# A change to a kernel

A Trainium2 kernel in raw Bass. Each change is traced through the code before it is run; then its result is given, and at the end why.

## The inputs

From the reference program:

~~~python
kernel_name = 'mk_vit_tower_cls_d1_tok_img1024_r4_862ef4'
~~~

The reference program's inputs, by name, type and shape:

~~~text
x: float32 [16, 3, 128, 128]
cls_tok: float32 [1, 1, 256]
L0_tok_W: float32 [256, 768]
L0_tok_b: float32 [256]
L0_attn_qkv_w: float32 [256, 768]
L0_attn_qkv_b: float32 [768]
L0_attn_out_w: float32 [256, 256]
L0_attn_out_b: float32 [256]
L0_attn_g_attn: float32 [256]
L0_attn_b_attn: float32 [256]
L0_attn_g1: float32 [256]
L0_attn_b1: float32 [256]
L0_attn_g2: float32 [256]
L0_attn_b2: float32 [256]
L0_attn_w_ctx: float32 [256, 256]
L0_attn_w_x: float32 [256, 256]
L0_attn_b_inl: float32 [256]
L0_attn_ff_w1: float32 [256, 1024]
L0_attn_ff_b1: float32 [1024]
L0_attn_ff_w2: float32 [1024, 256]
L0_attn_ff_b2: float32 [256]
L0_ffn_gate_w: float32 [8, 256]
L0_ffn_gate_b: float32 [8]
L0_ffn_w1: float32 [8, 256, 1024]
L0_ffn_b1: float32 [8, 1024]
L0_ffn_w2: float32 [8, 1024, 256]
L0_ffn_b2: float32 [8, 256]
~~~

## The kernel

This version passes the check below. Parts that the changes do not touch are left out, as marked.

~~~python
from contextlib import ExitStack
import concourse.bass as bass
from concourse import mybir
F32 = mybir.dt.float32
BF16 = mybir.dt.bfloat16
I32 = mybir.dt.int32
ALU = mybir.AluOpType
ACT = mybir.ActivationFunctionType
AX_X = mybir.AxisListType.X
P = 128
IMG = 16
PATCHES = 64
SEQ = PATCHES + 1
TOK = IMG * SEQ
D = 256
KD = D // P
KPATCH = 768 // P
NCH = 4
CI = IMG // NCH
CT = CI * SEQ
CP = CI * PATCHES
H = 16
HD = D // H
HG = H // KD
HB = 4
FF = 1024
KF = FF // P
ITERS = 8
DT = 0.1
EPS = 1e-5
E = 8
EH = 1024
KE = EH // P
WE = KD * EH + KE * D
NT = -(-TOK // P)
LAST = TOK - (NT - 1) * P
TP = NT * P
SLOT_TILES = (2 * TOK + E * (P - 1)) // P
ROW = D + 2
XR = 4
NEG = -3.0e38
VEC = (("tok_b", KD), ("cls", KD), ("g_attn", KD), ("b_attn", KD), ("g1", KD), ("b1", KD), ("g2", KD), ("b2", KD),
       ("b_inl", KD), ("qk_b", 2 * KD), ("out_b", KD), ("ff_b1", KF), ("ff_b2", KD), ("moe_b1", E * KE))
NVEC = sum(n for _, n in VEC)
# ... lines 45 to 60 left out
def vit_block(nc, patches, tok_w, qkv_w, out_w, ctx_w, x_w, ff1_w, ff2_w, moe_w, gate_w, vec, v_b, gate_b, moe_b2,
              out):
    slots = nc.dram_tensor("slots", (SLOT_TILES * P, ROW), F32, kind="Internal").ap()
    acc = nc.dram_tensor("acc", (TOK + P, D), F32, kind="Internal").ap()
    with ExitStack() as ctx:
        def sb(name, shape, dt=F32):
            return ctx.enter_context(nc.sbuf_tensor(name, shape, dt))
        def sem(name):
            return ctx.enter_context(nc.semaphore(name))
        def carve(flat, at, *dims):
            n = 1
            for d in dims:
                n *= d
            names = "abcd"[:len(dims)]
            view = flat[:, at:at + n].rearrange(f"p ({' '.join(names)}) -> p {' '.join(names)}",
                                                **dict(zip(names, dims)))
            return view, at + n
        W = sb("W", [P, E * WE])
        at = (E - 1) * WE
        wtok, at = carve(W, at, KPATCH, D)
        wqkv, at = carve(W, at, KD, 3 * D)
        wout, at = carve(W, at, KD, D)
        wctx, at = carve(W, at, KD, D)
        at = (E - 2) * WE
        wff1, at = carve(W, at, KD, FF)
        wff2, at = carve(W, at, KF, D)
        wx = sb("wx", [P, KD, D])
        wxd = sb("wxd", [P, KD, D])
        gate_t = sb("gate_t", [P, KD, E])
        vecs = sb("vecs", [P, NVEC])
        vec_at, at = {}, 0
        for name, n in VEC:
            vec_at[name] = at
            at += n
        def vcol(name, m=0, n=1):
            return vecs[:, vec_at[name] + m:vec_at[name] + m + n]
        vb_rows = sb("vb_rows", [P, D])
# ... lines 98 to 100 left out
        nT = sb("nT", [P, KD, TP])
        arena = sb("arena", [P, 4 * KD * TOK])
        x0T, _ = carve(arena, 0, KD, TOK)
        xsT, _ = carve(arena, KD * TOK, KD, TOK)
        eT, _ = carve(arena, 2 * KD * TOK, KD, TOK)
        rT, _ = carve(arena, 3 * KD * TOK, KD, TOK)
# ... lines 107 to 111 left out
        kx = [carve(arena, (2 * KD + i) * TOK, KD, HG, SEQ)[0] for i in range(2)]
# ... lines 113 to 122 left out
        sh, va = [], []
        for i in range(2):
            view, at = carve(arena, at, HG, SEQ)
            sh.append(view)
        for i in range(2):
            view, at = carve(arena, at, H, HD + 1)
            va.append(view)
        att, at = carve(arena, at, H, HD)
        assert at <= 2 * KD * TOK
        xi = sb("xi", [P, 2, KD, SEQ])
        qk = sb("qk", [P, 2, 2 * KD, SEQ])
        ffb_buf = qk[:, :, :, :].rearrange("p a b s -> p (a b s)").rearrange("p (k t) -> p k t", k=KD)
        mx = sb("mx", [P, 2, HG])
        rc = sb("rc", [P, H])
        at = 0
        rows, at = carve(arena, at, 2, NT * ROW)
        rows = [rows[:, k, :].rearrange("p (t n) -> p t n", t=NT) for k in range(2)]
        xin, at = carve(arena, at, XR, ROW)
        xt, at = carve(arena, at, 2, KD, P)
        hid, at = carve(arena, at, KE, P)
# ... lines 143 to 156 left out
        before = sb("before", [P, E, E])
# ... lines 158 to 164 left out
        empty = sb("empty", [P, ROW])
# ... lines 166 to 183 left out
        PS = ctx.enter_context(nc.psum_tensor("PS", [P, 8, 512], F32))
        S = {n: sem(n) for n in (
# ... lines 186 to 202 left out
        def chunk(c):
            return slice(c * CT, (c + 1) * CT)
        def over_k(ap, n):
            return ap.unsqueeze(1).broadcast_to([P, KD, n])
        def attention_steps(eng, step):
            step(0, 0)
            with eng.Fori(0, IMG // CI - 1) as c:
                for j in range(CI):
                    step(c * CI + (1 + j), (1 + j) % 2)
            for i in range(IMG - 3, IMG):
                step(i, i % 2)
        def expert_steps(eng, step):
            for i in range(2):
                step(i, i, 0)
            with eng.Fori(0, SLOT_TILES // XR - 1) as r:
                for j in range(XR):
                    step(r * XR + (2 + j), (2 + j) % XR, r + (2 + j) // XR)
            for i in range(SLOT_TILES - 2, SLOT_TILES):
                step(i, i % XR, i // XR)
        block = ctx.enter_context(nc.Block())
        @block.sync
        def _(sp):
            sp.dma_start(wtok, tok_w).then_inc(S["l_tok"], 16)
            for c in range(2):
                sp.dma_start(pt[c % 2], patches[c]).then_inc(S[f"l_pt{c}"], 16)
            sp.dma_start(vecs[:, :], vec).then_inc(S["l_vec"], 16)
            sp.dma_start(wqkv, qkv_w).then_inc(S["l_qkv"], 16)
            sp.dma_start(vb_rows[:, :], v_b.broadcast_to([P, D])).then_inc(S["l_rows"], 16)
            sp.dma_start(gb_rows[:, :], gate_b.broadcast_to([P, E])).then_inc(S["l_rows"], 16)
            sp.dma_start(b2_rows[:, :], moe_b2).then_inc(S["l_rows"], 16)
            sp.dma_start(gate_t[:, :, :], gate_w).then_inc(S["l_rows"], 16)
            for c in range(2, NCH):
                sp.wait_ge(S["tok"], c - 1)
                sp.dma_start(pt[c % 2], patches[c]).then_inc(S[f"l_pt{c}"], 16)
            sp.dma_start(wout, out_w).then_inc(S["l_mid"], 16)
            sp.dma_start(wctx, ctx_w).then_inc(S["l_mid"], 16)
            sp.dma_start(wx[:, :, :], x_w).then_inc(S["l_mid"], 16)
            sp.dma_start(wff1, ff1_w).then_inc(S["l_ff1"], 16)
            sp.dma_start(wff2, ff2_w).then_inc(S["l_ff2"], 16)
            for e in range(E - 2):
                sp.dma_start(W[:, e * WE:(e + 1) * WE], moe_w[e]).then_inc(S["l_moe"], 16)
            sp.wait_ge(S["z"], NCH)
            sp.dma_start(W[:, (E - 1) * WE:E * WE], moe_w[E - 1]).then_inc(S["l_moe_late"], 16)
            sp.wait_ge(S["f2"], KD * NCH)
            sp.dma_start(W[:, (E - 2) * WE:(E - 1) * WE], moe_w[E - 2]).then_inc(S["l_moe_late"], 16)
            for t in range(NT):
                n = P if t < NT - 1 else LAST
                sp.wait_ge(S["hrowev"], t + 1)
                sp.dma_start(acc[t * P:t * P + n, :], hrow[0:n, t % 2, :]).then_inc(S[f"acc_set{t % 2}"], 16)
            sp.wait_ge(S["scattered"], 16 * 2 * NT)
            def load_tile(i, ring):
                if not isinstance(i, int) or i >= XR:
                    sp.wait_ge(S["acc_add"], 16 * (i - (XR - 1)))
                sp.dma_start(xin[:, ring, :], slots[bass.ds(i * P, P), :]).then_inc(S[f"xin{ring}"], 16)
            for i in range(XR):
                load_tile(i, i)
            with sp.Fori(1, SLOT_TILES // XR) as r:
                for j in range(XR):
                    load_tile(r * XR + j, j)
            sp.wait_ge(S["acc_add"], 16 * SLOT_TILES)
            sp.dma_start(out, acc[0:TOK, :]).then_inc(S["out_done"], 16)
            sp.wait_ge(S["out_done"], 16)
        @block.gpsimd
        def _(pool):
            done = [0]
            def link(ins):
                done[0] += 1
                ins.then_inc(S["c_pool"], 1)
                pool.wait_ge(S["c_pool"], done[0])
# ... lines 272 to 291 left out
            pool.iota(iw[:, NT:2 * NT], pattern=[[P, NT]], base=0, channel_multiplier=1)
            pool.iota(iw[:, 2 * NT:2 * NT + SLOT_TILES], pattern=[[1, SLOT_TILES]], base=0, channel_multiplier=0)
            pool.iota(iw[:, 2 * NT + SLOT_TILES:], pattern=[[-1, E]], base=E,
                      channel_multiplier=0).then_inc(S["c_int"], 1)
            for t in range(SLOT_TILES):
                pool.dma_start(slots[t * P:(t + 1) * P, :], empty[:, :]).then_inc(S["slots_empty"], 16)
            pool.dma_start(acc[TOK:TOK + P, :], empty[:, 0:D]).then_inc(S["acc_dummies"], 16)
            def image_in(n, par):
                pool.wait_ge(S["xn"], n + 1)
                if not isinstance(n, int) or n >= 2:
                    pool.wait_ge(S["v"], n - 1)
                pool.tensor_copy(xi[:, par, :, :], nT[:, :, bass.ds(n * SEQ, SEQ)]).then_inc(S["xi"], 1)
            def keys_out(n, par):
                pool.wait_ge(S["qkev"], n + 1)
                if not isinstance(n, int) or n >= 2:
                    pool.wait_ge(S["scores"], 2 * n - 2)
                pool.tensor_tensor(kx[par][:, 1, :, :],
                                   qk[:, par, 2 * KD - 1, :].unsqueeze(1).broadcast_to([P, HG, SEQ]),
                                   head_of[:, :].unsqueeze(2).broadcast_to([P, HG, SEQ]),
                                   ALU.mult).then_inc(S["kx1"], 1)
            pool.wait_ge(S["tok"], NCH)
            image_in(0, 0)
            image_in(1, 1)
            keys_out(0, 0)
            def step(i, par):
                if not isinstance(i, int) or i + 2 < IMG:
                    image_in(i + 2, par)
                if not isinstance(i, int) or i + 1 < IMG:
                    keys_out(i + 1, 1 - par)
            attention_steps(pool, step)
            def r_of(n, c):
                pool.wait_ge(S["p9"], n)
                pool.wait_ge(S["xs"], n)
                pool.tensor_tensor(rT[:, :, chunk(c)], pe[:, c % 2, :, :], xsT[:, :, chunk(c)],
                                   ALU.subtract).then_inc(S["r"], 1)
            for c in range(NCH):
                r_of(c + 1, c)
            with pool.Fori(1, ITERS) as t:
                for c in range(NCH):
                    r_of(t * NCH + (c + 1), c)
            pool.wait_ge(S["slots_empty"], 16 * SLOT_TILES)
            pool.wait_ge(S["slot_no"], 1)
            for k in range(2):
                pool.wait_ge(S["row_ends"], 1)
# ... lines 336 to 346 left out
            pool.wait_ge(S["acc_set1"], 16 * (NT // 2))
            pool.wait_ge(S["acc_dummies"], 16)
            for i in range(SLOT_TILES):
                pool.wait_ge(S["yev"], i + 1)
# ... lines 351 to 358 left out
        def _(pe_):
            mm = pe_.matmul
            def norm_mean(n, c):
                pe_.wait_ge(n.ready, n.per_chunk * (c + 1))
                if c >= len(n.mean_banks):
                    pe_.wait_ge(n.centered, c - len(n.mean_banks) + 1)
                bank = n.mean_banks[c % len(n.mean_banks)]
                for k in range(KD):
                    last = mm(PS[:, bank, 0:CT], mean_m[:, :], n.source[:, k, chunk(c)], start=k == 0,
                              stop=k == KD - 1)
                last.then_inc(n.mean, 1)
            def norm_var(n, c):
                pe_.wait_ge(n.squared, c + 1)
                if c >= len(n.var_banks):
                    pe_.wait_ge(n.var_used, c - len(n.var_banks) + 1)
                bank = n.var_banks[c % len(n.var_banks)]
                for k in range(KD):
                    last = mm(PS[:, bank, 0:CT], mean_m[:, :], sq[:, c % 2, k, :], start=k == 0, stop=k == KD - 1)
                last.then_inc(n.var, 1)
            pe_.wait_ge(S["l_tok"], 16)
            pe_.wait_ge(S["c_dve"], 1)
            def embed(c):
                pe_.wait_ge(S[f"l_pt{c}"], 16)
                if c >= 2:
                    pe_.wait_ge(S["h"], c - 1)
                for m in range(KD):
                    for k in range(KPATCH):
                        last = mm(PS[:, 2 * (c % 2) + m, 0:CP], wtok[:, k, m * P:(m + 1) * P], pt[c % 2][:, k, :],
                                  start=k == 0, stop=k == KPATCH - 1)
                last.then_inc(S["tok"], 1)
# ... lines 389 to 394 left out
                if 0 <= s - 2 < NCH:
                    norm_var(n0, s - 2)
            QK_BANK, V_BANK, T_BANK = 6, 7, 4
            def queries_keys(n, par):
                pe_.wait_ge(S["xi"], n + 1)
                if not isinstance(n, int) or n >= 1:
                    pe_.wait_ge(S["qkev"], n)
                for m in range(2 * KD):
                    for k in range(KD):
                        last = mm(PS[:, QK_BANK, m * SEQ:(m + 1) * SEQ], wqkv[:, k, m * P:(m + 1) * P],
                                  xi[:, par, k, :], start=k == 0, stop=k == KD - 1)
                last.then_inc(S["qk"], 1)
            def values(n, par):
                if not isinstance(n, int) or n >= 2:
                    pe_.wait_ge(S["att"], n - 1)
                for k in range(KD):
                    last = mm(PS[0:SEQ, V_BANK, 0:D], xi[:, par, k, :], wqkv[:, k, 2 * D:3 * D], start=k == 0,
                              stop=k == KD - 1)
                last.then_inc(S["v"], 1)
            def scores(n, par, g):
                pe_.wait_ge(S["kx0"] if g == 0 else S["kx1"], n + 1)
                if not isinstance(n, int) or n >= 1:
                    pe_.wait_ge(S["sh"], 2 * n + g - 1)
                for b in range(2):
                    bank = PS[0:SEQ, 2 * g + b, 0:HB * SEQ]
                    mm(bank, identb[0:SEQ, 0:SEQ], maskb[0:SEQ, :, :].rearrange("p h s -> p (h s)"), start=True,
                       stop=False)
                    last = mm(bank, qk[:, par, g, :],
                              kx[par][:, g, HB * b:HB * b + HB, :].rearrange("p h s -> p (h s)"), start=False,
                              stop=True)
                last.then_inc(S["scores"], 1)
            def transposes(n, g):
                pe_.wait_ge(S["ex"], 2 * n + g + 1)
                if g == 1 or not isinstance(n, int) or n >= 1:
                    pe_.wait_ge(S["pT"], 2 * n + g)
                if g == 0 and (not isinstance(n, int) or n >= 1):
                    pe_.wait_ge(S["attn"], n)
                for h in range(HG):
                    last = pe_.transpose(PS[0:SEQ, T_BANK + h // HB, (h % HB) * SEQ:(h % HB + 1) * SEQ],
                                         ex[g][0:SEQ, h, :], ident[0:SEQ, 0:SEQ])
                last.then_inc(S["T"], 1)
            def weighted(n, par, g, last_image):
                pe_.wait_ge(S["pT"], 2 * n + g + 1)
                pe_.wait_ge(S["vev"], n + 1 if last_image else n + 2)
                for h in range(HG):
                    a = (g * HG + h) * (HD + 1)
                    last = mm(PS[0:SEQ, V_BANK, a:a + HD + 1],
                              pT[g][0:SEQ, h // HB, (h % HB) * SEQ:(h % HB + 1) * SEQ],
                              va[par][0:SEQ, g * HG + h, :], start=True, stop=True)
                last.then_inc(S["PV"], 1)
            def output_transposed(n):
                pe_.wait_ge(S["att"], n + 1)
                pe_.wait_ge(S["pT"], 2 * n + 2)
                for m in range(KD):
                    a = HB * SEQ + m * SEQ
                    last = pe_.transpose(PS[:, T_BANK + 1, a:a + SEQ],
                                         att[0:SEQ, m * HG:(m + 1) * HG, :].rearrange("p h d -> p (h d)"),
                                         ident[0:SEQ, 0:SEQ])
                last.then_inc(S["aT"], 1)
            pe_.wait_ge(S["l_qkv"], 16)
            pe_.wait_ge(n0.centered, NCH)
            pe_.wait_ge(S["v2"], NCH)
            queries_keys(0, 0)
            values(0, 0)
            for g in range(KD):
                scores(0, 0, g)
            def step(i, par):
                more = not isinstance(i, int) or i + 1 < IMG
                if more:
                    queries_keys(i + 1, 1 - par)
                if not isinstance(i, int) or i > 0:
                    output_transposed(i - 1)
                if more:
                    if isinstance(i, int) and i == 0:
                        pe_.wait_ge(S["vev"], 1)
                    values(i + 1, 1 - par)
                for g in range(KD):
                    transposes(i, g)
                    if more:
                        scores(i + 1, 1 - par, g)
                    weighted(i, par, g, not more)
            attention_steps(pe_, step)
            output_transposed(IMG - 1)
            def project(c):
                pe_.wait_ge(S["attn"], CI * (c + 1))
                if c >= 1:
                    pe_.wait_ge(S["ctx"], c)
                for m in range(KD):
                    for k in range(KD):
                        last = mm(PS[:, 4 + m, 0:CT], wout[:, k, m * P:(m + 1) * P], nT[:, k, chunk(c)],
                                  start=k == 0, stop=k == KD - 1)
                last.then_inc(S["o"], 1)
            def drive(c, w, rhs, begin):
                for m in range(KD):
                    for k in range(KD):
                        last = mm(PS[:, 2 * c + m, 0:CT], w[:, k, m * P:(m + 1) * P], rhs[:, k, chunk(c)],
                                  start=begin and k == 0, stop=not begin and k == KD - 1, skip_group_check=True)
                return last
            def context(c):
                pe_.wait_ge(S["ctx"], c + 1)
                drive(c, wctx, nT, True).then_inc(S["z"], 1)
            pe_.wait_ge(S["l_mid"], 16 * 3)
            pe_.wait_ge(S["attn"], IMG)
            pe_.wait_ge(S["sh"], 2 * IMG)
            project(0)
            project(1)
# ... lines 501 to 517 left out
            for c in range(NCH):
                pe_.wait_ge(n1.done, c + 1)
                drive(c, wx, xsT, False).then_inc(S["z"], 1)
            pe_.wait_ge(S["wxd"], 1)
            with pe_.Fori(0, ITERS - 1) as t:
                for c in range(NCH):
                    pe_.wait_ge(S["e"], t * NCH + (c + 1))
                    drive(c, wxd, eT, False).then_inc(S["z"], 1)
            def ff_in(c, m):
                i = c * KF + m
                if m == 0:
                    pe_.wait_ge(n2.done, c + 1)
                if i >= 2:
                    pe_.wait_ge(S["fh"], i - 1)
                for k in range(KD):
                    last = mm(PS[:, 4 + i % 2, 0:CT], wff1[:, k, m * P:(m + 1) * P], xsT[:, k, chunk(c)],
                              start=k == 0, stop=k == KD - 1)
                last.then_inc(S["f1"], 1)
            def ff_out(c, m):
                if m == 0:
                    pe_.wait_ge(S["fh"], KF * (c + 1))
                if c >= 1:
                    pe_.wait_ge(S["ffb"], KD * (c - 1) + m + 1)
                for k in range(KF):
                    last = mm(PS[:, 6 + m, 0:CT], wff2[:, k, m * P:(m + 1) * P], fh[c % 2][:, k, :], start=k == 0,
                              stop=k == KF - 1)
                last.then_inc(S["f2"], 1)
# ... lines 545 to 571 left out
            def route_tile(t):
                pe_.wait_ge(n3.done, min((t * P + P - 1) // CT + 1, NCH))
                for k in range(KD):
                    last = mm(PS[:, 4, t * E:(t + 1) * E], nT[:, k, t * P:(t + 1) * P], gate_t[:, k, :],
                              start=k == 0, stop=k == KD - 1)
                last.then_inc(S["logit"], 1)
            def row_tile(t):
                if t >= 3:
                    pe_.wait_ge(S["rowev"], t - 2)
                for k in range(KD):
                    last = pe_.transpose(PS[:, 5 + t % 3, k * P:(k + 1) * P], nT[:, k, t * P:(t + 1) * P],
                                         ident[:, :])
                last.then_inc(S["rowT"], 1)
# ... lines 585 to 604 left out
            mm(PS[:, 0, 0:NT * E], below[:, :], mem, start=True, stop=True)
            mm(PS[:, 1, 0:NT * E], ones[:, :], mem, start=True, stop=True).then_inc(S["cum"], 1)
            pe_.wait_ge(S["gates"], 1)
            for t in range(NT):
# ... lines 609 to 624 left out
            def input_tile(i, ring, lap):
                pe_.wait_ge(S[f"xin{ring}"], 16 * (lap + 1))
                if not isinstance(i, int) or i >= 1:
                    pe_.wait_ge(S["xtev"], i)
                for k in range(KD):
                    last = pe_.transpose(PS[:, 5, k * P:(k + 1) * P], xin[:, ring, k * P:(k + 1) * P], ident[:, :])
                last.then_inc(S["xt"], 1)
            def expert_of(i):
                return pe_.value_load(tile_expert[0:1, bass.ds(i, 1)], min_val=0, max_val=E - 1)
            def layer1(i, ring):
                w = expert_of(i) * WE
                pe_.wait_ge(S["xtev"], i + 1)
                if not isinstance(i, int) or i >= 1:
                    pe_.wait_ge(S["zev"], i)
                for h in range(EH // 512):
                    for k in range(KD):
                        last = mm(PS[:, h, :], xt[:, ring % 2, k, :], W[:, bass.ds(w + (k * EH + h * 512), 512)],
                                  start=k == 0, stop=k == KD - 1)
                last.then_inc(S["l1"], 1)
            def hidden_transposed(i):
                pe_.wait_ge(S["zev"], i + 1)
                if not isinstance(i, int) or i >= 1:
                    pe_.wait_ge(S["hrelu"], i)
                for m in range(KE):
                    last = pe_.transpose(PS[:, 2 + m // 4, (m % 4) * P:(m % 4 + 1) * P], zs[:, m * P:(m + 1) * P],
                                         ident[:, :])
                last.then_inc(S["hid"], 1)
            def layer2(i):
                w = expert_of(i) * WE
                pe_.wait_ge(S["hrelu"], i + 1)
                if not isinstance(i, int) or i >= 1:
                    pe_.wait_ge(S["yev"], i)
                for m in range(KE):
                    last = mm(PS[:, 4, 0:D], hid[:, m, :], W[:, bass.ds(w + (KD * EH + m * D), D)],
                              start=m == 0, stop=m == KE - 1)
                last.then_inc(S["l2"], 1)
            pe_.wait_ge(S["l_moe"], 16 * (E - 2))
            pe_.wait_ge(S["l_moe_late"], 16 * 2)
            pe_.wait_ge(S["tile_expert"], 1)
# ... lines 664 to 666 left out
            def expert_step(i, ring, lap):
                hidden_transposed(i)
                if not isinstance(i, int) or i + 1 < SLOT_TILES:
                    layer1(i + 1, (ring + 1) % XR)
                if not isinstance(i, int) or i + 2 < SLOT_TILES:
                    input_tile(i + 2, (ring + 2) % XR, lap + (ring + 2) // XR)
                layer2(i)
            expert_steps(pe_, expert_step)
        @block.scalar
        def _(act):
            f = act.activation
            def norm_square(n, c):
                act.wait_ge(n.centered, c + 1)
                f(sq[:, c % 2, :, :], xc[:, c % 2, :, :], ACT.Square).then_inc(n.squared, 1)
            def norm_rstd(n, c):
                act.wait_ge(n.var, c + 1)
                if c >= 2:
                    act.wait_ge(n.done, c - 1)
                f(rs[:, c % 2, :], PS[:, n.var_banks[c % len(n.var_banks)], 0:CT], ACT.Ln,
                  bias=eps[:, 0:1]).then_inc(n.logged, 1)
                act.wait_ge(n.logged, c + 1)
                f(rs[:, c % 2, :], rs[:, c % 2, :], ACT.Exp, scale=-0.5).then_inc(n.rstd, 1)
            act.wait_ge(S["l_vec"], 16)
            act.wait_ge(S["c_dve"], 1)
            for s in range(NCH + 2):
                if s < NCH:
# ... lines 693 to 707 left out
            def probabilities(n, g):
                act.wait_ge(S["sh"], 2 * n + g + 1)
                if not isinstance(n, int) or n >= 1:
                    act.wait_ge(S["T"], 2 * n + g - 1)
                f(ex[g][0:SEQ, :, :], sh[g][0:SEQ, :, :], ACT.Exp, scale=float(HD) ** -0.5).then_inc(S["ex"], 1)
            def copy_transposed(n, g):
                act.wait_ge(S["T"], 2 * n + g + 1)
                if not isinstance(n, int) or n >= 1:
                    act.wait_ge(S["PV"], 2 * n + g - 1)
                f(pT[g][0:SEQ, :, :], PS[0:SEQ, 4:6, 0:HB * SEQ], ACT.Copy).then_inc(S["pT"], 1)
            def copy_output(n):
                act.wait_ge(S["aT"], n + 1)
                f(nT[:, :, bass.ds(n * SEQ, SEQ)],
                  PS[:, 5, HB * SEQ:(HB + KD) * SEQ].rearrange("p (k s) -> p k s", k=KD), ACT.Copy
                  ).then_inc(S["attn"], 1)
            for g in range(KD):
                probabilities(0, g)
            def step(i, par):
                if not isinstance(i, int) or i > 0:
                    copy_output(i - 1)
                for g in range(KD):
                    copy_transposed(i, g)
                    if not isinstance(i, int) or i + 1 < IMG:
                        probabilities(i + 1, g)
            attention_steps(act, step)
            copy_output(IMG - 1)
            def project_out(c):
                act.wait_ge(S["o"], c + 1)
                for m in range(KD):
                    last = f(nT[:, m, chunk(c)], PS[:, 4 + m, 0:CT], ACT.Identity, bias=vcol("out_b", m))
                last.then_inc(S["ctx"], 1)
# ... lines 739 to 750 left out
            def tanh(n, c, first):
                act.wait_ge(S["z"], n + NCH)
                if first and c < 2:
                    act.wait_ge(n1.done, NCH)
                else:
                    act.wait_ge(S["e"], n - 2)
                for m in range(KD):
                    last = f(u[:, c % 2, m, :], PS[:, 2 * c + m, 0:CT], ACT.Tanh, bias=vcol("b_inl", m))
                last.then_inc(S["u"], 1)
            def decay(n, c, first):
                act.wait_ge(S["e"], n)
                if not (first and c < 2):
                    act.wait_ge(S["r"], n - 2)
                f(pe[:, c % 2, :, :], eT[:, :, chunk(c)], ACT.Copy, scale=1.0 - DT).then_inc(S["p9"], 1)
            def iteration(n, first):
                for c in range(NCH):
                    tanh(n + (c + 1), c, first)
                    if c >= 1:
                        decay(n + c, c - 1, first)
                decay(n + NCH, NCH - 1, first)
            iteration(0, True)
            with act.Fori(1, ITERS) as t:
                iteration(t * NCH, False)
            norm_square(n2, 0)
            norm_square(n2, 1)
            norm_rstd(n2, 0)
            norm_square(n2, 2)
# ... lines 778 to 781 left out
            def gelu(c, m):
                i = c * KF + m
                act.wait_ge(S["f1"], i + 1)
                if c >= 2 and m == 0:
                    act.wait_ge(S["f2"], KD * (c - 1))
                f(fh[c % 2][:, m, :], PS[:, 4 + i % 2, 0:CT], ACT.Gelu, bias=vcol("ff_b1", m)).then_inc(S["fh"], 1)
            def ff_bias(c):
                for m in range(KD):
                    act.wait_ge(S["f2"], KD * c + m + 1)
                    if c >= 1 and m == 0:
                        act.wait_ge(S["x3"], c)
                    f(ffb_buf[:, m, :], PS[:, 6 + m, 0:CT], ACT.Identity, bias=vcol("ff_b2", m)
                      ).then_inc(S["ffb"], 1)
# ... lines 795 to 798 left out
            for c in range(2, NCH):
                for m in range(KF):
                    gelu(c, m)
                    if m == KF - 2:
                        norm_square(n3, c - 2)
                norm_rstd(n3, c - 2)
                ff_bias(c - 1)
            norm_square(n3, 2)
            norm_rstd(n3, 2)
# ... lines 808 to 831 left out
            def relu(i, ring, lap):
                e = act.value_load(tile_expert[0:1, bass.ds(i, 1)], min_val=0, max_val=E - 1)
                f(b1t[:, ring % 2, :], vecs[:, bass.ds(e * KE + vec_at["moe_b1"], KE)], ACT.Copy
                  ).then_inc(S["b1t"], 1)
                act.wait_ge(S["b1t"], i + 1)
                act.wait_ge(S["hid"], i + 1)
                if not isinstance(i, int) or i > 0:
                    act.wait_ge(S["l2"], i)
                for m in range(KE):
                    last = f(hid[:, m, :], PS[:, 2 + m // 4, (m % 4) * P:(m % 4 + 1) * P], ACT.Relu,
                             bias=b1t[:, ring % 2, m:m + 1])
                last.then_inc(S["hrelu"], 1)
# ... lines 844 to 846 left out
        def _(dve):
# ... lines 848 to 856 left out
            def norm_center(n, c):
                dve.wait_ge(n.mean, c + 1)
                tt(xc[:, c % 2, :, :], n.source[:, :, chunk(c)],
                   over_k(PS[:, n.mean_banks[c % len(n.mean_banks)], 0:CT], CT), ALU.subtract
                   ).then_inc(n.centered, 1)
            def norm_out(n, c, dst, affine=None):
                dve.wait_ge(n.rstd, c + 1)
                ins = tt(dst[:, :, chunk(c)], xc[:, c % 2, :, :], over_k(rs[:, c % 2, :], CT), ALU.mult)
                if affine is None:
                    ins.then_inc(n.done, 1)
                    return
                ins.then_inc(n.scaled, 1)
                dve.wait_ge(n.scaled, c + 1)
                for m in range(KD):
                    ins = ts(dst[:, m, chunk(c)], dst[:, m, chunk(c)], vcol(affine[0], m), vcol(affine[1], m),
                             ALU.mult, ALU.add)
                ins.then_inc(n.done, 1)
            for s in range(1, NCH + 2):
                if s - 1 < NCH:
                    norm_center(n0, s - 1)
                if s == 1:
# ... lines 878 to 880 left out
                    dve.wait_ge(S["c_dve"], 2)
                    ts(valid[:, :], token_no, float(TOK), None, ALU.is_lt).then_inc(S["c_dve"], 1)
                if s >= 2:
                    c = s - 2
# ... lines 885 to 895 left out
                    for m in range(KD):
                        last = ts(nT[:, m, chunk(c)], nT[:, m, chunk(c)], vcol("g_attn", m), vcol("b_attn", m),
                                  ALU.mult, ALU.add)
                    last.then_inc(S["xn"], CI)
            def keys_queries_out(n, par):
                dve.wait_ge(S["qk"], n + 1)
                if not isinstance(n, int) or n >= 2:
                    dve.wait_ge(S["scores"], 2 * n - 2)
                tt(qk[:, par, :, :], PS[:, 6, 0:2 * KD * SEQ].rearrange("p (m s) -> p m s", m=2 * KD),
                   vcol("qk_b", 0, 2 * KD).unsqueeze(2).broadcast_to([P, 2 * KD, SEQ]), ALU.add
                   ).then_inc(S["qkev"], 1)
                dve.wait_ge(S["qkev"], n + 1)
                tt(kx[par][:, 0, :, :], qk[:, par, KD, :].unsqueeze(1).broadcast_to([P, HG, SEQ]),
                   head_of[:, :].unsqueeze(2).broadcast_to([P, HG, SEQ]), ALU.mult).then_inc(S["kx0"], 1)
            def values_out(n, par):
                dve.wait_ge(S["v"], n + 1)
                tt(va[par][0:SEQ, :, 0:HD], PS[0:SEQ, 7, 0:D].rearrange("p (h d) -> p h d", h=H),
                   vb_rows[0:SEQ, :].rearrange("p (h d) -> p h d", h=H), ALU.add).then_inc(S["vev"], 1)
            def less_max(n, g):
                dve.wait_ge(S["scores"], 2 * n + g + 1)
                score = PS[0:SEQ, 2 * g:2 * g + 2, 0:HB * SEQ].rearrange("p b (h s) -> p b h s", h=HB)
                dve.tensor_reduce(mx[0:SEQ, g, :], score, AX_X, ALU.max).then_inc(S["mx"], 1)
                dve.wait_ge(S["mx"], 2 * n + g + 1)
                if not isinstance(n, int) or n >= 1:
                    dve.wait_ge(S["ex"], 2 * n + g - 1)
                tt(sh[g][0:SEQ, :, :].rearrange("p (b h) s -> p b h s", b=2), score,
                   mx[0:SEQ, g, :].rearrange("p (b h) -> p b h", b=2).unsqueeze(3).broadcast_to([SEQ, 2, HB, SEQ]),
                   ALU.subtract).then_inc(S["sh"], 1)
            def normalize(n):
                dve.wait_ge(S["PV"], 2 * n + 2)
                o = PS[0:SEQ, 7, 0:H * (HD + 1)].rearrange("p (h d) -> p h d", h=H)
                dve.reciprocal(rc[0:SEQ, :], o[:, :, HD]).then_inc(S["rc"], 1)
                dve.wait_ge(S["rc"], n + 1)
                if not isinstance(n, int) or n >= 1:
                    dve.wait_ge(S["aT"], n)
                tt(att[0:SEQ, :, :], o[:, :, 0:HD], rc[0:SEQ, :].unsqueeze(2).broadcast_to([SEQ, H, HD]), ALU.mult
                   ).then_inc(S["att"], 1)
            for i in range(2):
                dve.memset(va[i][0:SEQ, :, HD:HD + 1], 1.0)
            dve.wait_ge(S["l_rows"], 16 * 4)
            keys_queries_out(0, 0)
            values_out(0, 0)
            for g in range(KD):
                less_max(0, g)
            def step(i, par):
                if not isinstance(i, int) or i > 0:
                    normalize(i - 1)
                if not isinstance(i, int) or i + 1 < IMG:
                    keys_queries_out(i + 1, 1 - par)
                    values_out(i + 1, 1 - par)
                    for g in range(KD):
                        less_max(i + 1, g)
            attention_steps(dve, step)
            normalize(IMG - 1)
            def add_attention(c):
                dve.wait_ge(S["ctx"], c + 1)
                tt(x0T[:, :, chunk(c)], x0T[:, :, chunk(c)], nT[:, :, chunk(c)], ALU.add).then_inc(S["x1"], 1)
            dve.wait_ge(S["l_mid"], 16 * 3)
            ts(wxd[:, :, :], wx[:, :, :], DT * DT, None, ALU.mult).then_inc(S["wxd"], 1)
# ... lines 955 to 966 left out
            def advance(n, c, first):
                dve.wait_ge(S["u"], n)
                if first:
                    tt(eT[:, :, chunk(c)], u[:, c % 2, :, :], xsT[:, :, chunk(c)], ALU.subtract).then_inc(S["e"], 1)
                else:
                    dve.wait_ge(S["r"], n - NCH)
                    tt(eT[:, :, chunk(c)], u[:, c % 2, :, :], rT[:, :, chunk(c)], ALU.add).then_inc(S["e"], 1)
                dve.wait_ge(S["e"], n)
                dve.scalar_tensor_tensor(out=xsT[:, :, chunk(c)], in0=eT[:, :, chunk(c)], scalar=DT * DT,
                                         in1=xsT[:, :, chunk(c)], op0=ALU.mult, op1=ALU.add).then_inc(S["xs"], 1)
            for c in range(NCH):
                advance(c + 1, c, True)
# ... lines 979 to 982 left out
            for c in range(NCH):
                dve.wait_ge(S["xs"], (ITERS - 1) * NCH + c + 1)
                tt(x0T[:, :, chunk(c)], x0T[:, :, chunk(c)], xsT[:, :, chunk(c)], ALU.add).then_inc(S["x2"], 1)
            norm_center(n2, 0)
            norm_center(n2, 1)
# ... lines 988 to 993 left out
            def residual(c):
                dve.wait_ge(S["ffb"], KD * (c + 1))
                tt(x0T[:, :, chunk(c)], x0T[:, :, chunk(c)], ffb_buf[:, :, :], ALU.add).then_inc(S["x3"], 1)
                dve.wait_ge(S["x3"], c + 1)
                tt(hT[:, :, chunk(c)], hT[:, :, chunk(c)], x0T[:, :, chunk(c)], ALU.add).then_inc(S["hp"], 1)
            dve.wait_ge(S["z"], NCH)
            dve.memset(nT[:, :, TOK:TP], 0.0)
# ... lines 1001 to 1011 left out
            def link(ins):
                done[0] += 1
                ins.then_inc(S["route"], 1)
                dve.wait_ge(S["route"], done[0])
            def over_e(ap):
                return ap.unsqueeze(2).broadcast_to([P, NT, E])
# ... lines 1018 to 1047 left out
            link(tt(scr2[:, :, :], oh[1][:, :, :], over_e(s9[:, 4, :]), ALU.mult))
            tt(gates[:, :, :], scr[:, :, :], scr2[:, :, :], ALU.add).then_inc(S["gates"], 1)
            dve.wait_ge(S["cum"], 1)
            count = PS[:, 1, 0:NT * E].rearrange("p (t e) -> p t e", t=NT)
# ... lines 1052 to 1070 left out
            def input_out(i, ring):
                dve.wait_ge(S["xt"], i + 1)
                if not isinstance(i, int) or i >= 2:
                    dve.wait_ge(S["l1"], i - 1)
                dve.tensor_copy(xt[:, ring % 2, :, :], PS[:, 5, 0:D].rearrange("p (k t) -> p k t", k=KD)
                                ).then_inc(S["xtev"], 1)
            def hidden_out(i):
                dve.wait_ge(S["l1"], i + 1)
                if not isinstance(i, int) or i >= 1:
                    dve.wait_ge(S["hid"], i)
                dve.tensor_copy(zs.rearrange("p (b n) -> p b n", b=2), PS[:, 0:2, :]).then_inc(S["zev"], 1)
            def gated(i, ring):
                dve.wait_ge(S["l2"], i + 1)
                if not isinstance(i, int) or i >= 2:
                    dve.wait_ge(S["acc_add"], 16 * (i - 1))
                ts(yt[:, ring % 2, :], PS[:, 4, 0:D], xin[:, ring, D:D + 1], None, ALU.mult).then_inc(S["yev"], 1)
# ... lines 1087 to 1089 left out
            def expert_step(i, ring, lap):
                if not isinstance(i, int) or i + 1 < SLOT_TILES:
                    hidden_out(i + 1)
                if not isinstance(i, int) or i + 2 < SLOT_TILES:
                    input_out(i + 2, (ring + 2) % XR)
                gated(i, ring)
            expert_steps(dve, expert_step)
def by_partition(w):
    return w.reshape(w.shape[0] // P, P, -1).transpose(1, 0, 2)
def columns(b):
    return b.reshape(-1, P).T
# ... lines 1101 to 1121 left out
def kernel(**inputs):
# ... lines 1123 to 1127 left out
    for name, a in layout(np, {n: np.asarray(v) for n, v in inputs.items()}).items():
        a = np.ascontiguousarray(a)
        arrays[name] = a
        args[name] = nc.dram_tensor(name, a.shape, F32, kind="ExternalInput").ap()
    out = nc.dram_tensor("out", (TOK, D), F32, kind="ExternalOutput").ap()
# ... lines 1133 to 1136 left out
~~~

## The check

Each version is built for the chip and then run in the instruction-level simulator with its race detector on. The run must end, and the outputs must be finite and agree with the reference within bounds. A version can fail by a data race, a semaphore race, a deadlock, NaN or inf, wrong values, a read of memory that it has not written, or a refusal by the build. The simulator fills memory that was never written with NaN and refuses most reads of bytes that still belong to an earlier tile. The race detector takes semaphore waits and drains, with what follows from them, as order. Queue order serves between TensorE's matmuls and transposes, except in the row-tile case below; on another engine it does not order a compute instruction's write after an earlier compute instruction's read, whatever the distance. It also counts as data races, when nothing orders them, two engines on one PSUM bank and 32-partition quadrant, reads included; two matmuls from different row tiles of one tiling mode into one bank and quadrant; and two Pool instructions in which different Q7 cores both read or both write the same 16 partitions, the cores being counted from each operand's start partition. A wait on an engine's compute instruction covers its earlier compute instructions. Most reads of SBUF or PSUM bytes last written under another tensor's name are refused, padding included.

## Change 1, to the kernel above

~~~diff
--- before.py
+++ after.py
@@ -84,6 +84,7 @@
         at = (E - 2) * WE
         wff1, at = carve(W, at, KD, FF)
         wff2, at = carve(W, at, KF, D)
+        qk, _ = carve(W, (E - 3) * WE, 2, 2 * KD, 2 * SEQ)
         wx = sb("wx", [P, KD, D])
         wxd = sb("wxd", [P, KD, D])
         gate_t = sb("gate_t", [P, KD, E])
@@ -129,9 +130,8 @@
             va.append(view)
         att, at = carve(arena, at, H, HD)
         assert at <= 2 * KD * TOK
-        xi = sb("xi", [P, 2, KD, SEQ])
-        qk = sb("qk", [P, 2, 2 * KD, SEQ])
-        ffb_buf = qk[:, :, :, :].rearrange("p a b s -> p (a b s)").rearrange("p (k t) -> p k t", k=KD)
+        xi = sb("xi", [P, 2, KD, 2 * SEQ])
+        ffb_buf = xi[:, :, :, :].rearrange("p a b s -> p (a b s)").rearrange("p (k t) -> p k t", k=KD)
         mx = sb("mx", [P, 2, HG])
         rc = sb("rc", [P, H])
         at = 0
@@ -205,12 +205,12 @@
         def over_k(ap, n):
             return ap.unsqueeze(1).broadcast_to([P, KD, n])
         def attention_steps(eng, step):
-            step(0, 0)
+            step(0, 0, 0)
             with eng.Fori(0, IMG // CI - 1) as c:
                 for j in range(CI):
-                    step(c * CI + (1 + j), (1 + j) % 2)
+                    step(c * CI + (1 + j), (1 + j) % CI, c * (CI // 2) + (2 + j) // 2)
             for i in range(IMG - 3, IMG):
-                step(i, i % 2)
+                step(i, i % CI, (i + 1) // 2)
         def expert_steps(eng, step):
             for i in range(2):
                 step(i, i, 0)
@@ -219,6 +219,7 @@
                     step(r * XR + (2 + j), (2 + j) % XR, r + (2 + j) // XR)
             for i in range(SLOT_TILES - 2, SLOT_TILES):
                 step(i, i % XR, i // XR)
+        QK_AT = HB * SEQ
         block = ctx.enter_context(nc.Block())
         @block.sync
         def _(sp):
@@ -239,8 +240,10 @@
             sp.dma_start(wx[:, :, :], x_w).then_inc(S["l_mid"], 16)
             sp.dma_start(wff1, ff1_w).then_inc(S["l_ff1"], 16)
             sp.dma_start(wff2, ff2_w).then_inc(S["l_ff2"], 16)
-            for e in range(E - 2):
+            for e in range(E - 3):
                 sp.dma_start(W[:, e * WE:(e + 1) * WE], moe_w[e]).then_inc(S["l_moe"], 16)
+            sp.wait_ge(S["scores"], 2 * IMG)
+            sp.dma_start(W[:, (E - 3) * WE:(E - 2) * WE], moe_w[E - 3]).then_inc(S["l_moe"], 16)
             sp.wait_ge(S["z"], NCH)
             sp.dma_start(W[:, (E - 1) * WE:E * WE], moe_w[E - 1]).then_inc(S["l_moe_late"], 16)
             sp.wait_ge(S["f2"], KD * NCH)
@@ -293,31 +296,29 @@
             pool.iota(iw[:, 2 * NT:2 * NT + SLOT_TILES], pattern=[[1, SLOT_TILES]], base=0, channel_multiplier=0)
             pool.iota(iw[:, 2 * NT + SLOT_TILES:], pattern=[[-1, E]], base=E,
                       channel_multiplier=0).then_inc(S["c_int"], 1)
-            for t in range(SLOT_TILES):
-                pool.dma_start(slots[t * P:(t + 1) * P, :], empty[:, :]).then_inc(S["slots_empty"], 16)
-            pool.dma_start(acc[TOK:TOK + P, :], empty[:, 0:D]).then_inc(S["acc_dummies"], 16)
-            def image_in(n, par):
-                pool.wait_ge(S["xn"], n + 1)
-                if not isinstance(n, int) or n >= 2:
-                    pool.wait_ge(S["v"], n - 1)
-                pool.tensor_copy(xi[:, par, :, :], nT[:, :, bass.ds(n * SEQ, SEQ)]).then_inc(S["xi"], 1)
-            def keys_out(n, par):
-                pool.wait_ge(S["qkev"], n + 1)
+            def pair_in(p, pp):
+                pool.wait_ge(S["xn"], 2 * p + 2)
+                if not isinstance(p, int) or p >= 2:
+                    pool.wait_ge(S["v"], 2 * p - 2)
+                pool.tensor_copy(xi[:, pp, :, :], nT[:, :, bass.ds(p * (2 * SEQ), 2 * SEQ)]).then_inc(S["xi"], 1)
+            def keys_out(n, pos, p):
+                pool.wait_ge(S["qkev"], p + 1)
                 if not isinstance(n, int) or n >= 2:
                     pool.wait_ge(S["scores"], 2 * n - 2)
-                pool.tensor_tensor(kx[par][:, 1, :, :],
-                                   qk[:, par, 2 * KD - 1, :].unsqueeze(1).broadcast_to([P, HG, SEQ]),
+                half = pos % 2 * SEQ
+                pool.tensor_tensor(kx[pos % 2][:, 1, :, :],
+                                   qk[:, pos // 2, 2 * KD - 1, half:half + SEQ].unsqueeze(1).broadcast_to([P, HG, SEQ]),
                                    head_of[:, :].unsqueeze(2).broadcast_to([P, HG, SEQ]),
                                    ALU.mult).then_inc(S["kx1"], 1)
             pool.wait_ge(S["tok"], NCH)
-            image_in(0, 0)
-            image_in(1, 1)
-            keys_out(0, 0)
-            def step(i, par):
-                if not isinstance(i, int) or i + 2 < IMG:
-                    image_in(i + 2, par)
+            pair_in(0, 0)
+            pair_in(1, 1)
+            keys_out(0, 0, 0)
+            def step(i, pos, p):
+                if pos % 2 == 1 and (not isinstance(i, int) or i + 3 < IMG):
+                    pair_in(p + 1, (pos // 2) % 2)
                 if not isinstance(i, int) or i + 1 < IMG:
-                    keys_out(i + 1, 1 - par)
+                    keys_out(i + 1, (pos + 1) % CI, p)
             attention_steps(pool, step)
             def r_of(n, c):
                 pool.wait_ge(S["p9"], n)
@@ -329,6 +330,9 @@
             with pool.Fori(1, ITERS) as t:
                 for c in range(NCH):
                     r_of(t * NCH + (c + 1), c)
+            for t in range(SLOT_TILES):
+                pool.dma_start(slots[t * P:(t + 1) * P, :], empty[:, :]).then_inc(S["slots_empty"], 16)
+            pool.dma_start(acc[TOK:TOK + P, :], empty[:, 0:D]).then_inc(S["acc_dummies"], 16)
             pool.wait_ge(S["slots_empty"], 16 * SLOT_TILES)
             pool.wait_ge(S["slot_no"], 1)
             for k in range(2):
@@ -395,23 +399,27 @@
                 if 0 <= s - 2 < NCH:
                     norm_var(n0, s - 2)
             QK_BANK, V_BANK, T_BANK = 6, 7, 4
-            def queries_keys(n, par):
-                pe_.wait_ge(S["xi"], n + 1)
-                if not isinstance(n, int) or n >= 1:
-                    pe_.wait_ge(S["qkev"], n)
+            def queries_keys(p, pp):
+                pe_.wait_ge(S["xi"], p + 1)
+                if not isinstance(p, int) or p >= 1:
+                    pe_.wait_ge(S["qkev"], p)
                 for m in range(2 * KD):
+                    to = PS[:, QK_BANK, m * 2 * SEQ:(m + 1) * 2 * SEQ]
+                    if m == 2 * KD - 1:
+                        to = PS[:, 3, QK_AT:QK_AT + 2 * SEQ]
+                        if not isinstance(p, int) or p >= 1:
+                            pe_.wait_ge(S["sh"], 4 * p)
                     for k in range(KD):
-                        last = mm(PS[:, QK_BANK, m * SEQ:(m + 1) * SEQ], wqkv[:, k, m * P:(m + 1) * P],
-                                  xi[:, par, k, :], start=k == 0, stop=k == KD - 1)
+                        last = mm(to, wqkv[:, k, m * P:(m + 1) * P], xi[:, pp, k, :], start=k == 0, stop=k == KD - 1)
                 last.then_inc(S["qk"], 1)
-            def values(n, par):
+            def values(n, pos):
                 if not isinstance(n, int) or n >= 2:
                     pe_.wait_ge(S["att"], n - 1)
                 for k in range(KD):
-                    last = mm(PS[0:SEQ, V_BANK, 0:D], xi[:, par, k, :], wqkv[:, k, 2 * D:3 * D], start=k == 0,
-                              stop=k == KD - 1)
+                    last = mm(PS[0:SEQ, V_BANK, 0:D], xi[:, pos // 2, k, pos % 2 * SEQ:(pos % 2 + 1) * SEQ],
+                              wqkv[:, k, 2 * D:3 * D], start=k == 0, stop=k == KD - 1)
                 last.then_inc(S["v"], 1)
-            def scores(n, par, g):
+            def scores(n, pos, g):
                 pe_.wait_ge(S["kx0"] if g == 0 else S["kx1"], n + 1)
                 if not isinstance(n, int) or n >= 1:
                     pe_.wait_ge(S["sh"], 2 * n + g - 1)
@@ -419,8 +427,8 @@
                     bank = PS[0:SEQ, 2 * g + b, 0:HB * SEQ]
                     mm(bank, identb[0:SEQ, 0:SEQ], maskb[0:SEQ, :, :].rearrange("p h s -> p (h s)"), start=True,
                        stop=False)
-                    last = mm(bank, qk[:, par, g, :],
-                              kx[par][:, g, HB * b:HB * b + HB, :].rearrange("p h s -> p (h s)"), start=False,
+                    last = mm(bank, qk[:, pos // 2, g, pos % 2 * SEQ:(pos % 2 + 1) * SEQ],
+                              kx[pos % 2][:, g, HB * b:HB * b + HB, :].rearrange("p h s -> p (h s)"), start=False,
                               stop=True)
                 last.then_inc(S["scores"], 1)
             def transposes(n, g):
@@ -458,21 +466,22 @@
             values(0, 0)
             for g in range(KD):
                 scores(0, 0, g)
-            def step(i, par):
+            def step(i, pos, p):
                 more = not isinstance(i, int) or i + 1 < IMG
-                if more:
-                    queries_keys(i + 1, 1 - par)
+                after = (pos + 1) % CI
+                if more and after % 2 == 0:
+                    queries_keys(p, after // 2)
                 if not isinstance(i, int) or i > 0:
                     output_transposed(i - 1)
                 if more:
                     if isinstance(i, int) and i == 0:
                         pe_.wait_ge(S["vev"], 1)
-                    values(i + 1, 1 - par)
+                    values(i + 1, after)
                 for g in range(KD):
                     transposes(i, g)
                     if more:
-                        scores(i + 1, 1 - par, g)
-                    weighted(i, par, g, not more)
+                        scores(i + 1, after, g)
+                    weighted(i, pos % 2, g, not more)
             attention_steps(pe_, step)
             output_transposed(IMG - 1)
             def project(c):
@@ -686,6 +695,7 @@
                   bias=eps[:, 0:1]).then_inc(n.logged, 1)
                 act.wait_ge(n.logged, c + 1)
                 f(rs[:, c % 2, :], rs[:, c % 2, :], ACT.Exp, scale=-0.5).then_inc(n.rstd, 1)
+            act.preload_act_table_set("natural_log_exp_and_others")
             act.wait_ge(S["l_vec"], 16)
             act.wait_ge(S["c_dve"], 1)
             for s in range(NCH + 2):
@@ -722,12 +732,13 @@
                   ).then_inc(S["attn"], 1)
             for g in range(KD):
                 probabilities(0, g)
-            def step(i, par):
+            def step(i, pos, p):
                 if not isinstance(i, int) or i > 0:
                     copy_output(i - 1)
                 for g in range(KD):
                     copy_transposed(i, g)
-                    if not isinstance(i, int) or i + 1 < IMG:
+                if not isinstance(i, int) or i + 1 < IMG:
+                    for g in range(KD):
                         probabilities(i + 1, g)
             attention_steps(act, step)
             copy_output(IMG - 1)
@@ -771,6 +782,7 @@
             iteration(0, True)
             with act.Fori(1, ITERS) as t:
                 iteration(t * NCH, False)
+            act.preload_act_table_set("natural_log_exp_and_others")
             norm_square(n2, 0)
             norm_square(n2, 1)
             norm_rstd(n2, 0)
@@ -801,6 +813,7 @@
                     gelu(c, m)
                     if m == KF - 2:
                         norm_square(n3, c - 2)
+                act.preload_act_table_set("natural_log_exp_and_others")
                 norm_rstd(n3, c - 2)
                 ff_bias(c - 1)
             norm_square(n3, 2)
@@ -897,15 +910,22 @@
                         last = ts(nT[:, m, chunk(c)], nT[:, m, chunk(c)], vcol("g_attn", m), vcol("b_attn", m),
                                   ALU.mult, ALU.add)
                     last.then_inc(S["xn"], CI)
-            def keys_queries_out(n, par):
-                dve.wait_ge(S["qk"], n + 1)
+            def keys_queries_out(p, pp):
+                dve.wait_ge(S["qk"], p + 1)
+                if not isinstance(p, int) or p >= 2:
+                    dve.wait_ge(S["scores"], 4 * p - 4)
+                n = 2 * KD - 1
+                tt(qk[:, pp, 0:n, :], PS[:, 6, 0:n * 2 * SEQ].rearrange("p (m s) -> p m s", m=n),
+                   vcol("qk_b", 0, n).unsqueeze(2).broadcast_to([P, n, 2 * SEQ]), ALU.add)
+                tt(qk[:, pp, n, :], PS[:, 3, QK_AT:QK_AT + 2 * SEQ], vcol("qk_b", n).broadcast_to([P, 2 * SEQ]),
+                   ALU.add).then_inc(S["qkev"], 1)
+            def keys_out(n, pos, p):
+                dve.wait_ge(S["qkev"], p + 1)
                 if not isinstance(n, int) or n >= 2:
                     dve.wait_ge(S["scores"], 2 * n - 2)
-                tt(qk[:, par, :, :], PS[:, 6, 0:2 * KD * SEQ].rearrange("p (m s) -> p m s", m=2 * KD),
-                   vcol("qk_b", 0, 2 * KD).unsqueeze(2).broadcast_to([P, 2 * KD, SEQ]), ALU.add
-                   ).then_inc(S["qkev"], 1)
-                dve.wait_ge(S["qkev"], n + 1)
-                tt(kx[par][:, 0, :, :], qk[:, par, KD, :].unsqueeze(1).broadcast_to([P, HG, SEQ]),
+                half = pos % 2 * SEQ
+                tt(kx[pos % 2][:, 0, :, :],
+                   qk[:, pos // 2, KD, half:half + SEQ].unsqueeze(1).broadcast_to([P, HG, SEQ]),
                    head_of[:, :].unsqueeze(2).broadcast_to([P, HG, SEQ]), ALU.mult).then_inc(S["kx0"], 1)
             def values_out(n, par):
                 dve.wait_ge(S["v"], n + 1)
@@ -934,15 +954,19 @@
                 dve.memset(va[i][0:SEQ, :, HD:HD + 1], 1.0)
             dve.wait_ge(S["l_rows"], 16 * 4)
             keys_queries_out(0, 0)
+            keys_out(0, 0, 0)
             values_out(0, 0)
             for g in range(KD):
                 less_max(0, g)
-            def step(i, par):
+            def step(i, pos, p):
+                after = (pos + 1) % CI
                 if not isinstance(i, int) or i > 0:
                     normalize(i - 1)
                 if not isinstance(i, int) or i + 1 < IMG:
-                    keys_queries_out(i + 1, 1 - par)
-                    values_out(i + 1, 1 - par)
+                    if after % 2 == 0:
+                        keys_queries_out(p, after // 2)
+                    keys_out(i + 1, after, p)
+                    values_out(i + 1, after % 2)
                     for g in range(KD):
                         less_max(i + 1, g)
             attention_steps(dve, step)
~~~

### Trace

**Step 1. Hunks.**
- `qk` becomes a carve of `W` at slot E-3=5, dims 2×4×130.
- `xi` grows to 2×2×130; `ffb_buf` becomes a view of `xi`.
- `attention_steps` passes `pos` and pair index `p`.
- `QK_AT` = 260.
- SP: the moe_w[5] load moves behind `scores` ≥ 32.
- Pool: `pair_in` replaces `image_in`, `keys_out` is re-indexed, and the slot and dummy DMAs move after the `r_of` loops.
- PE: `queries_keys` works per pair, with three blocks in bank 6 and the fourth in bank 3; `values`, `scores` and `step` are re-indexed.
- ACT: three table preloads; both copies now precede both probabilities.
- DVE: `keys_queries_out` works per pair with two adds, and `keys_out` is split off.

**Step 2. Indices.** The loop runs c=0..2, so i = 4c+1+j covers 1..12. Value p = 2c+(2+j)//2 gives i=1:1, 2:1, 3:2, 4:2, 12:6. The tail gives 13:7, 14:7, 15:8. Thus p=(i+1)//2, the pair of image i+1, and pos=i%4. PE calls `queries_keys(p, after // 2)` at i=1 (pair 1, slot 1), i=3 (pair 2, slot 0), 11 (pair 6, slot 0) and 13 (pair 7, slot 1). `after` is (i+1)%4, so `pos // 2` selects the slot and `pos % 2` the half. DVE uses the same condition. Every index agrees.

**Step 3. The qk bytes in W.** WE = 2·1024+8·256 = 4096; `qk` takes 1040 columns from 5·4096. Weights wff1 and wff2 fill slot 6 exactly (2048+2048), and slot 7 is filled by 1536+1536+512+512. Early expert loads are now e=0..4. Does the late load overwrite live data? SP waits `scores` ≥ 32, after scores(15,1). That matmul waited for kx1 ≥ 16, and scores(15,0) for kx0 ≥ 16, so all DVE and Pool reads of `qk` are finished too. `l_moe` still totals 6·16 = 96, which PE awaits. SP has already issued every load attention needs, so its new wait blocks nothing upstream. The name is W throughout.

**Step 4. xi.** Does `pair_in` overwrite a live slot? Pair 2 waits v ≥ 2, so values 0 and 1 are done, and queries_keys(0) preceded them. Pair 7 is called by Pool at i=11 (p=6, slot 1) and waits v ≥ 12: images 10 and 11, pair 5, are finished. At i=13 the test 16<16 stops the call. RAW: `pe_.wait_ge(S["xi"], p + 1)` precedes both values of the pair on PE. xn ≥ 2p+2 reaches 16 for p=7, and the columns end at 1040. `ffb_buf` has 520 elements as 2×260, matching CT; ACT writes it only after `f2`, which comes after all of PE's attention matmuls. Can copy_output(n) on ACT overwrite nT before Pool reads it? It needs aT, hence scores of that image, hence its xi. That closes.

**Step 5. Bank 6.** Three blocks end at 390 of 512 fp32. `pe_.wait_ge(S["qkev"], p)` covers the preceding pair's read: the increment sits on DVE's second add, and a wait on it covers the first.

**Step 6. Bank 3, now shared.** Scores for g=1, b=1 use columns 0:260 of bank 3; the fourth block uses 260:390, inside the bank. Can its start flag or write hit scores still being read? Pair 1 is issued at PE step 1 and waits sh ≥ 4, meaning less_max(1,1) is complete; pair 7 waits sh ≥ 28, through image 13. Its scores group is stopped, so clearing bits loses no open sum. The two k matmuls are adjacent, so their own sum stays intact.

The reverse direction: could scores(2p,1) write bank 3 while DVE reads the fourth block? It waits kx1 ≥ 2p+1, and Pool's multiply waits `qkev` ≥ p+1, which follows that DVE read. The g=0 scores touch banks 0 and 1. For p=0, embedding used banks 0 to 3; PE waits for all `n0.centered` first, and that depends on h through `n.ready`. The n0 bank lists are left out, but `centered` and `v2` are both awaited for all four chunks.

**Step 7. DVE side.** Is the qk slot free? For p=2 the wait is scores ≥ 4 (images 0 and 1 done); for p=7 it is 24 (images 0..11). In the loop p=1 gives `4*p-4` = 0, a wait met at once; slot 1 has no earlier tenant, so nothing needed ordering. `keys_out` waits qkev ≥ p+1 before reading block 2, the RAW through the engine's own pipeline. WAR of DVE's earlier kx0 read is carried by kx0 → PE → scores → DVE. Buffer kx[pos%2] for n waits scores ≥ 2n-2, images through n-2. Operands: each add has one PSUM input, and the second add's bias is a [P,1] column broadcast to 130. Pool touches only SBUF.

**Step 8. Is there a cycle?** PE step 1: queries_keys(1) needs xi ≥ 2 (preloaded), qkev ≥ 1, sh ≥ 4. DVE less_max(1,1) in its step 0 needs scores 4, issued in PE step 0, and ex ≥ 2, issued before ACT's step 0. Middle, i=7, p=4: sh ≥ 16 is less_max(7,1) in DVE step 6, needing scores 16 from PE step 6 and ex ≥ 14 from ACT step 5. Pool at i=7 waits v ≥ 8, values(7) of PE step 6. For i=13: sh ≥ 28 comes from DVE step 12. No wait points forward.

**Step 9. ACT reorder.** Copy_transposed(i,1) now precedes probabilities(i+1,0). It needs T ≥ 2i+2; transposes(i,1) needs ex ≥ 2i+2, from ACT step i-1, and pT ≥ 2i+1. In front of it, weighted(i,0) needs vev i+2, and scores(i+1,0) needs kx0 and sh ≥ 2i+1. DVE reaches those without ex of image i+1: less_max(i+1,1) asks only ex ≥ 2i+2. No cycle. Buffer ex[g] still waits T ≥ 2n+g-1, and pT keeps its PV wait.

**Step 10. Other pieces.** The moved DMAs read `empty`, its own tensor with an earlier writer (partly left out). Their only printed waits, `slots_empty` and `acc_dummies`, follow on Pool, and the first scatter comes after the `slots_empty` wait. Acc rows TOK.. do not overlap SP's rows. `preload_act_table_set` names a set that the Trainium skill gives as holding both exp and ln; a missing function would be handled by the build's own loads. Whether the builder accepts this call cannot be read here. SBUF shrinks: qk frees 2080 bytes, xi adds 1040.

**Step 11. Forecast.** No fault was found. The riskiest new access is the fourth block in bank 3 beside the scores; `pe_.wait_ge(S["sh"], 4 * p)` closes one side, and the kx1 wait in `scores` the other. Residual doubt is the preload call and the hidden bank lists. A pass is expected.

Verdict before the run: it passes the check (chance of passing: 85 in 100).

### Result

The version was refused by the build.

~~~text
IndexError: slice (Some(390), Some(520), None) for dimension 2 is out of range [0, 512] for [128, 8, 512]
  line 1157, in kernel: vit_block(nc, out=out, **args)
  line 362, in vit_block: @block.tensor
  line 465, in _: queries_keys(0, 0)
  line 407, in queries_keys: to = PS[:, QK_BANK, m * 2 * SEQ:(m + 1) * 2 * SEQ]
~~~

## Trying a fix

The message refuses the slice 390:520 of PSUM dimension 2, whose extent is 512, at `to = PS[:, QK_BANK, m * 2 * SEQ:(m + 1) * 2 * SEQ]`, reached from `queries_keys(0, 0)`. SEQ is 65, so a block is 130 columns. For m = 0, 1, 2 the blocks end at 130, 260 and 390. At m = 2 * KD - 1 = 3 the line asks for 390:520. The change added this line before the test for the last block; Python evaluates the slice at once, so the later assignment to bank 3 comes too late, although no matmul would use the first view. A repair has to choose the bank before slicing and keep the `sh` wait ahead of the bank 3 matmuls. An if/else does both at the faulty place. The DVE read slices only 0:390 of bank 6.

~~~diff
--- before.py
+++ after.py
@@ -405,6 +405,7 @@
                     pe_.wait_ge(S["qkev"], p)
                 for m in range(2 * KD):
-                    to = PS[:, QK_BANK, m * 2 * SEQ:(m + 1) * 2 * SEQ]
-                    if m == 2 * KD - 1:
+                    if m < 2 * KD - 1:
+                        to = PS[:, QK_BANK, m * 2 * SEQ:(m + 1) * 2 * SEQ]
+                    else:
                         to = PS[:, 3, QK_AT:QK_AT + 2 * SEQ]
                         if not isinstance(p, int) or p >= 1:
~~~

Bank 6 is now sliced only for blocks 0 to 2, up to column 390, and block 3 takes 260:390 of bank 3, both inside 512. No wait, count or allocation moves. The build stopped in the tensor block, so the scalar and vector blocks may hide a further refusal, above all `preload_act_table_set` or the [P, 1] bias broadcast. The `sh` and `kx1` waits order both sides of bank 3, so a pass is likely. Chance of passing: 85 in 100.

The patched version passed the check.

The pass confirms that the refused slice was the only fault the check finds, and that `preload_act_table_set` and the bias broadcast build; the patched version was not run on a chip. The patch cures the fault and gives up nothing: the matmul destinations, the `sh` wait and the pairing of images stay as the change set them out. The printed code shows no second place to mend.

## Why change 1 failed

The rule comes from the message: the builder checks a slice against the declared shape when the slice is made, whether or not an instruction uses it. Before the change these lines were protected by their size: four blocks of SEQ columns end at 4·65 = 260, within the bank, and one expression served all four. The discarded slice never reached an instruction, so the patch alters no destination that the change intended.

On a chip. The build refuses this version, so no program exists and nothing reaches a chip.

The trace in hindsight. Step 5 missed the fault. Its sentence "Three blocks end at 390 of 512 fp32" is true, but the step counted only the slices that matmuls use, as if the bank 6 expression were evaluated only for m = 0 to 2. Step 6 then treated the overriding bank 3 slice as if it were the only one formed for the fourth block. Its waits hold, and so do step 7's counts: `4 * p - 4` gives 0 for p = 1 and 24 for p = 7. Step 11's "No fault was found" rests on that omission, and its forecast of a pass was false. The patched version keeps the preload call and passes, which settles the doubt that steps 10 and 11 left open.

To carry over. When a change gives the last trip of a loop a different destination by overwriting a default, evaluate the default slice for that last trip too and compare its end with the tensor's declared shape. The builder refuses an out-of-range slice even if no instruction uses it.
